# A change to a kernel

A Trainium2 kernel in Tile for eight cores. Each change is traced through the code before it is run; then its result is given, and at the end why.

## The inputs

From the reference program:

~~~python
kernel_name = 'mk_xattn_ffn_d1_seqx_r4_c6ec25'
~~~

The reference program's inputs, by name, type and shape, before any split over the cores:

~~~text
x: bfloat16 [16, 128, 256]
ctx_1024: bfloat16 [16, 128, 256]
L0_xattn_wqg: bfloat16 [256]
L0_xattn_bqg: bfloat16 [256]
L0_xattn_wkg: bfloat16 [256]
L0_xattn_bkg: bfloat16 [256]
L0_xattn_wvg: bfloat16 [256]
L0_xattn_bvg: bfloat16 [256]
L0_xattn_wql: bfloat16 [256]
L0_xattn_bql: bfloat16 [256]
L0_xattn_wkl: bfloat16 [256]
L0_xattn_bkl: bfloat16 [256]
L0_xattn_wvl: bfloat16 [256]
L0_xattn_bvl: bfloat16 [256]
L0_xattn_wp: bfloat16 [256]
L0_xattn_bp: bfloat16 [256]
L0_ffn_gate_w: bfloat16 [256, 8]
L0_ffn_w1: bfloat16 [8, 256, 1024]
L0_ffn_b1: bfloat16 [8, 1024]
L0_ffn_w2: bfloat16 [8, 1024, 256]
L0_ffn_b2: bfloat16 [8, 256]
~~~

## The kernel

This version passes the check below.

~~~python
from contextlib import ExitStack
import concourse.bass as bass
import concourse.tile as tile
from concourse import mybir
from concourse.libnrt import PhysicalAddress, get_dma_mask_from_physical, logical_to_physical_core_id
BF = mybir.dt.bfloat16
F16 = mybir.dt.float16
F32 = mybir.dt.float32
I32 = mybir.dt.int32
ALU = mybir.AluOpType
ACTF = mybir.ActivationFunctionType
AX = mybir.AxisListType
ET = mybir.EngineType
def input_shard_spec():
    ax = ("core_a", "core_b", "hbm")
    return {
        "x": (ax, None, None),
        "ctx_1024": (ax, None, None),
        "L0_ffn_w1": (None, None, "hbm"),
        "L0_ffn_b1": (None, "hbm"),
        "L0_ffn_w2": (None, "hbm", None),
    }
def kernel(tc, ins, outs):
    nc = tc.nc
    P = 128
    NW = (5, 2, 6, 8, 6, 10)
    x, ctx, out = ins["x"], ins["ctx_1024"], outs[0]
    L = lambda n: ins["L0_xattn_" + n]
    row = lambda ap: ap[:].unsqueeze(0)
    V, A, G, T, S = nc.vector, nc.scalar, nc.gpsimd, nc.tensor, nc.sync
    with (
        tc.sbuf_pool(name="const", bufs=1) as cp,
        tc.sbuf_pool(name="wk", bufs=1) as wp,
        tc.sbuf_pool(name="wgt", bufs=1) as wg,
        tc.sbuf_pool(name="hp", bufs=2) as hp,
        tc.psum_pool(name="po_", bufs=2) as pp,
        tc.manual_schedule(engines={ET.PE, ET.Activation, ET.DVE, ET.Pool, ET.SP}),
        ExitStack() as late,
    ):
        early = ExitStack()
        pa = early.enter_context(tc.psum_pool(name="pa", bufs=3))
        ph = early.enter_context(tc.psum_pool(name="ph", bufs=3))
        def bank(shape, dt, name, pool=None):
            pool = pool or pa
            return pool.tile(shape, dt, name=name, tag="bank")
        xs = wp.tile([P, 2, 256], BF, name="xs")
        cs = wp.tile([P, 2, 256], BF, name="cs")
        wq = cp.tile([P, 2, 256], BF, name="wq")
        krow = cp.tile([P, 2, 2, 256], BF, name="krow")
        brow = cp.tile([P, 2, 256], BF, name="brow")
        vv = cp.tile([5, 256], BF, name="vv")
        wpr = cp.tile([1, 256], BF, name="wpr")
        gw = cp.tile([P, 2, 8], BF, name="gw")
        b1r = cp.tile([P, 128], BF, name="b1r")
        b2r = cp.tile([P, 256], BF, name="b2r")
        w1t = [wg.tile([P, 2, 512], BF, name=f"w1_{e}") for e in range(8)]
        w2t = [wg.tile([P, 4, 256], BF, name=f"w2_{e}") for e in range(8)]
        def load_w(i):
            e = i // 2
            if i % 2 == 0:
                S.dma_start(out=w1t[e][:], in_=ins["L0_ffn_w1"][e, :, :].rearrange("(k p) f -> p k f", p=P))
            else:
                S.dma_start(out=w2t[e][:], in_=ins["L0_ffn_w2"][e, :, :].rearrange("(t p) d -> p t d", p=P))
        vrow = lambda i: vv[i:i + 1, :]
        A.preload_act_table_set("natural_log_exp_and_others")
        S.dma_start(out=xs[:], in_=x[:, :, :].rearrange("b n c -> n b c"))
        A.dma_start(out=cs[:], in_=ctx[:, :, :].rearrange("b n c -> n b c"))
        bro = lambda n: row(L(n)).to_broadcast([P, 256])
        S.dma_start(out=krow[:, 0, 0, :], in_=bro("wkg"))
        A.dma_start(out=wq[:, 0, :], in_=bro("wqg"))
        S.dma_start(out=krow[:, 0, 1, :], in_=bro("wkl"))
        A.dma_start(out=wq[:, 1, :], in_=bro("wql"))
        S.dma_start(out=gw[:], in_=ins["L0_ffn_gate_w"][:, :].rearrange("(k p) e -> p k e", p=P))
        S.dma_start(out=wpr[:], in_=row(L("wp")))
        S.dma_start(out=vrow(0), in_=row(L("bp")))
        ident = cp.tile([P, P], BF, name="ident")
        V.memset(ident[:], 0.0)
        V.memset(b1r[:], 0.0)
        V.memset(b2r[:], 0.0)
        G.affine_select(out=ident[:], in_=ident[:], compare_op=ALU.not_equal, fill=1.0, base=0, pattern=[[-1, P]], channel_multiplier=1)
        for i, n in ((0, "bqg"), (1, "bql")):
            G.dma_start(out=brow[:, i, :], in_=bro(n))
        for i, n in ((0, "bkg"), (1, "bkl")):
            G.dma_start(out=krow[:, 1, i, :], in_=bro(n))
        for i, n in ((2, "wvl"), (4, "bvl")):
            G.dma_start(out=vrow(i), in_=row(L(n)))
        load_w(0)
        for i, n in ((1, "wvg"), (3, "bvg")):
            S.dma_start(out=vrow(i), in_=row(L(n)))
        for i in range(1, 3):
            load_w(i)
        S.dma_start(out=b1r[0:32, :], in_=ins["L0_ffn_b1"][:, :].rearrange("e (t f) -> (e t) f", f=128))
        load_w(3)
        load_w(4)
        S.dma_start(out=b2r[0:8, :], in_=ins["L0_ffn_b2"][:, :])
        for i in range(5, 10):
            load_w(i)
        tri = cp.tile([P, P], BF, name="tri")
        ones = cp.tile([P, P], BF, name="ones")
        tie = cp.tile([1, 2, 8], BF, name="tie")
        epsc = cp.tile([P, 1], F32, name="epsc")
        aTb = [wp.tile([P, 4, P], BF, name=f"aTb{b}") for b in range(2)]
        V.memset(ones[:], 1.0)
        step1 = cp.tile([P, 18], F32, name="step1")
        mskp = cp.tile([P, 2, 9], BF, name="mskp")
        msk = mskp[:, :, 0:8]
        V.memset(mskp[:], 0.0)
        V.memset(step1[:], 1.0)
        V.memset(step1[:, 8:9], 0.0)
        mcs = cp.tile([P, 19], BF, name="mcs")
        V.memset(mcs[:, 0:1], 0.0)
        V.memset(epsc[:], 1e-5)
        ci = wp.tile([1, 19], I32, name="ci")
        for i, c in enumerate((1, 2, 256)):
            V.memset(ci[0:1, i:i + 1], c)
        least = cp.tile([1, 2, 8], F32, name="least")
        V.memset(least[0:1, 0, :], 1.0)
        V.memset(least[0:1, 1, :], 0.0)
        cx = wp.tile([1, 16], I32, name="cx")
        gz = cp.tile([P, 2, 2, 2, 8], BF, name="gz")
        V.memset(gz[:], 0.0)
        for b in range(2):
            V.memset(aTb[b][:], 0.0)
        ctp = bank([P, 2, 2, 128], BF, "ctp")
        xtp = bank([P, 2, 2, 128], BF, "xtp")
        warm = [bank([P, 4, 128], F32, "warm0")]
        def keep_warm(n, wide=False):
            for _ in range(n):
                if wide:
                    T.matmul(warm[-1][:], lhsT=ones[:], rhs=ones[:].unsqueeze(1).to_broadcast([P, 4, 128]), start=True, stop=True)
                else:
                    T.matmul(warm[-1][:, 0, :], lhsT=ones[:], rhs=ones[:], start=True, stop=True)
        keep_warm(NW[0], True)
        yT = wp.tile([P, 2, 768], BF, name="yT")
        yP = wp.tile([P, 2, 768], BF, name="yP")
        yr = wp.tile([P, 2, 512], BF, name="yr")
        xo = wp.tile([P, 2, 768], BF, name="xo")
        xr = wp.tile([P, 2, 768], BF, name="xr")
        yl = [wp.tile([P, 2, 256], BF, name=f"yl{i}") for i in range(7)]
        y7 = wp.tile([P, 2, 768], BF, name="y7")
        for t in yl[0:4]:
            V.memset(t[:], 0.0)
        for t in yl[4:6]:
            A.copy(out=t[:], in_=aTb[0][:].rearrange("p (k a) n -> p k (a n)", k=2))
        st = wp.tile([P, 2, 6], F32, name="st")
        mv = wp.tile([P, 2, 2], F32, name="mv")
        rs = wp.tile([P, 2], F32, name="rs")
        q0 = wp.tile([P, 2, 256], BF, name="q0")
        qq = wp.tile([P, 2, 2, 256], BF, name="qq")
        kk = [wp.tile([P, 2, 256], BF, name=f"kk{b}") for b in range(2)]
        gmean = cp.tile([P, 8], F32, name="gmean")
        gwc = cp.tile([P, 2, 8], F32, name="gwc")
        wp2 = cp.tile([P, 2], F32, name="wp2")
        xT = wp.tile([P, 2, 2, 128], BF, name="xT")
        cT = wp.tile([P, 2, 2, 128], BF, name="cT")
        colp = bank([P, 12], F32, "colp", ph)
        for b in range(2):
            V.bn_stats(out=st[:, b, :], in_=xs[:, b, :])
            V.bn_aggr(out=mv[:, b, :], in_=st[:, b, :])
            A.activation(out=rs[:, b:b + 1], in_=mv[:, b, 1:2], func=ACTF.Ln, bias=epsc[:], scale=1.0)
            A.activation(out=rs[:, b:b + 1], in_=rs[:, b:b + 1], func=ACTF.Exp, scale=-0.5)
        def mk_kk(eng, b, g):
            eng.tensor_tensor(out=kk[b][:, g, :], in0=cs[:, b, :], in1=krow[:, 0, g, :], op=ALU.mult)
        def mk_q0(b):
            V.tensor_scalar(out=q0[:, b, :], in0=xs[:, b, :], scalar1=mv[:, b, 0:1], scalar2=rs[:, b:b + 1], op0=ALU.subtract, op1=ALU.mult)
        def mk_qq(b, g):
            V.tensor_tensor(out=qq[:, b, g, :], in0=q0[:, b, :], in1=wq[:, g, :], op=ALU.mult)
        mk_kk(G, 1, 0)
        mk_kk(V, 0, 0)
        mk_q0(0)
        mk_kk(V, 0, 1)
        mk_qq(0, 0)
        mk_qq(0, 1)
        mk_q0(1)
        mk_kk(V, 1, 1)
        mk_qq(1, 0)
        for h in range(2):
            for b in range(2):
                T.transpose(ctp[:, h, b, :], cs[:, b, h * 128:(h + 1) * 128], ident[:])
        for h in range(2):
            for b in range(2):
                T.transpose(xtp[:, h, b, :], xs[:, b, h * 128:(h + 1) * 128], ident[:])
        A.copy(out=cT[:], in_=ctp[:])
        A.copy(out=xT[:], in_=xtp[:])
        scs = [bank([P, 4, 64], F32, f"sc{b}", ph) for b in range(2)]
        begun = {}
        def sc_mm(b, bq, bk, gs=(0, 1), stop=False):
            for g in gs:
                for p in range(2):
                    for u in range(2):
                        c = p * 128 + u * 64
                        lt = brow[:, g, c:c + 64] if bq else qq[:, b, g, c:c + 64]
                        rt = krow[:, 1, g, c:c + 64] if bk else kk[b][:, g, c:c + 64]
                        T.matmul(scs[b][u * 64:(u + 1) * 64, g * 2 + p, :], lhsT=lt, rhs=rt, start=(b, u) not in begun, stop=(stop and g == 1 and p == 1), skip_group_check=True)
                        begun[b, u] = True
        mxs = [wp.tile([P, 2, 4], F32, name=f"mx{b}") for b in range(2)]
        def row_max(b):
            V.tensor_reduce(out=mxs[b][:, 0, :], in_=scs[b][:], axis=AX.X, op=ALU.max)
        def neg_max(b):
            V.tensor_scalar(out=mxs[b][:, 1, :], in0=mxs[b][:, 0, :], scalar1=-1.0 / 16.0, scalar2=None, op0=ALU.mult)
        a, c = (0,), (1,)
        keep_warm(NW[1])
        sc_mm(0, True, False)
        sc_mm(0, True, True, a)
        sc_mm(0, False, False, a)
        sc_mm(0, False, True, a)
        sc_mm(0, False, False, c)
        sc_mm(0, True, True, c)
        sc_mm(0, False, True, c, stop=True)
        row_max(0)
        mk_qq(1, 1)
        sc_mm(1, True, True)
        for h in range(2):
            T.matmul(colp[:, 8 + h:9 + h], lhsT=wpr[0:1, h * 128:(h + 1) * 128], rhs=ones[0:1, 0:1], start=True, stop=True)
        for k in range(2):
            T.matmul(colp[:, 0:8], lhsT=ones[:], rhs=gw[:, k, :], start=(k == 0), stop=(k == 1))
        sc_mm(1, True, False)
        for g in range(2):
            sc_mm(1, False, True, (g,))
            sc_mm(1, False, False, (g,), stop=True)
        colb = bank([P, 2, 6], BF, "colb", pp)
        b1c = cp.tile([P, 32], F32, name="b1c")
        for h in range(2):
            T.transpose(colb[:, h, 0:5], vv[:, h * 128:(h + 1) * 128], ident[0:5, 0:5])
        keep_warm(NW[2])
        neg_max(0)
        V.tensor_scalar(out=gmean[:], in0=colp[:, 0:8], scalar1=1.0 / 256.0, scalar2=None, op0=ALU.mult)
        V.tensor_scalar(out=wp2[:], in0=colp[:, 8:10], scalar1=2.0, scalar2=None, op0=ALU.mult)
        V.tensor_tensor(out=gwc[:], in0=gw[:], in1=gmean[:].unsqueeze(1).to_broadcast([P, 2, 8]), op=ALU.subtract)
        tiei = cp.tile([1, 2, 8], F32, name="tiei")
        G.iota(tiei[:], pattern=[[0, 2], [1, 8]], base=0, channel_multiplier=0, allow_small_or_imprecise_dtypes=True)
        G.tensor_scalar(out=tie[:], in0=tiei[:], scalar1=-1e-30, scalar2=None, op0=ALU.mult)
        gh = cp.tile([P, 2, 2, 8], BF, name="gh")
        gwp = cp.tile([P, 2, 8], F32, name="gwp")
        gph = cp.tile([P, 2, 2, 8], BF, name="gph")
        G.tensor_copy(out=gh[:, 0, :, :], in_=gwc[:])
        G.tensor_tensor(out=gh[:, 1, :, :], in0=gwc[:], in1=gh[:, 0, :, :], op=ALU.subtract)
        G.tensor_tensor(out=gwp[:], in0=gwc[:], in1=wp2[:].unsqueeze(2).to_broadcast([P, 2, 8]), op=ALU.mult)
        G.tensor_copy(out=gph[:, 0, :, :], in_=gwp[:])
        G.tensor_tensor(out=gph[:, 1, :, :], in0=gwp[:], in1=gph[:, 0, :, :], op=ALU.subtract)
        for u in range(2):
            G.tensor_copy(out=gz[u * 64:(u + 1) * 64, u, :, :, :], in_=gph[u * 64:(u + 1) * 64, :, :, :])
        w64 = cp.tile([P, 2, 2, 64], BF, name="w64")
        for p in range(2):
            V.tensor_scalar(out=w64[:, :, p, :], in0=ident[:].rearrange("k (u d) -> k u d", u=2), scalar1=wp2[:, p:p + 1], scalar2=None, op0=ALU.mult)
        vT = {(g, h): wp.tile([P, 2, 128], BF, name=f"vT{g}{h}") for g in range(2) for h in range(2)}
        exs = [wp.tile([P, 4, 64], F32, name=f"ex{b}") for b in range(2)]
        sms = [wp.tile([P, 4], F32, name=f"sm{b}") for b in range(2)]
        ats = [wp.tile([P, 4, 64], BF, name=f"at{b}") for b in range(2)]
        rcs = [wp.tile([P, 4], F32, name=f"r{b}") for b in range(2)]
        vcol = cp.tile([P, 2, 6], F32, name="vcol")
        bpc = cp.tile([P, 2], BF, name="bpc")
        def recip(b, js):
            V.reciprocal(out=rcs[b][:, js], in_=sms[b][:, js])
        def norm_a(b, js):
            V.tensor_tensor(out=ats[b][:, js, :], in0=exs[b][:, js, :], in1=rcs[b][:, js].unsqueeze(2).to_broadcast([P, 2, 64]), op=ALU.mult)
        ja, jb = slice(0, 2), slice(2, 4)
        def mk_vT(eng, g, h):
            eng.tensor_scalar(out=vT[g, h][:], in0=cT[:, h, :, :], scalar1=vcol[:, h, 1 + g:2 + g], scalar2=vcol[:, h, 3 + g:4 + g], op0=ALU.mult, op1=ALU.add)
        for j in range(4):
            A.activation(out=exs[0][:, j, :], in_=scs[0][:, j, :], func=ACTF.Exp, scale=1.0 / 16.0, bias=mxs[0][:, 1, j:j + 1], accum_out=sms[0][:, j:j + 1])
        row_max(1)
        V.tensor_copy(out=vcol[:, :, 0:5], in_=colb[:, :, 0:5])
        V.tensor_copy(out=bpc[:], in_=colb[:, :, 0])
        neg_max(1)
        for j in range(4):
            A.activation(out=exs[1][:, j, :], in_=scs[1][:, j, :], func=ACTF.Exp, scale=1.0 / 16.0, bias=mxs[1][:, 1, j:j + 1], accum_out=sms[1][:, j:j + 1])
        recip(0, ja)
        mk_vT(V, 0, 0)
        norm_a(0, ja)
        recip(0, jb)
        mk_vT(V, 1, 1)
        norm_a(0, jb)
        recip(1, ja)
        norm_a(1, ja)
        recip(1, jb)
        norm_a(1, jb)
        mk_vT(G, 0, 1)
        mk_vT(G, 1, 0)
        iotap1 = cp.tile([P, 512], F16, name="iotap1")
        G.affine_select(out=tri[:], in_=ones[:], compare_op=ALU.is_ge, fill=0.0, base=0, pattern=[[1, P]], channel_multiplier=-1)
        G.iota(iotap1[:], pattern=[[1, 512]], base=1, channel_multiplier=0, allow_small_or_imprecise_dtypes=True)
        for t in (xo, xr):
            G.memset(t[:, :, 512:768], 0.0)
        zps = bank([P, 2, 8], F32, "zps", ph)
        def z_pre():
            T.matmul(zps[:], lhsT=ones[0:1, :], rhs=tie[:], start=True, stop=False, skip_group_check=True)
            for b in range(2):
                for p in range(2):
                    for l in range(2):
                        T.matmul(zps[:, b, :], lhsT=xT[:, p, b, :], rhs=gh[:, l, p, :], start=False, stop=False, skip_group_check=True)
            for p in range(2):
                for l in range(2):
                    T.matmul(zps[:], lhsT=bpc[:, p:p + 1].to_broadcast([P, P]), rhs=gh[:, l, p, :].unsqueeze(1).to_broadcast([P, 2, 8]), start=False, stop=False, skip_group_check=True)
        pos = []
        def po_pre(b):
            po = bank([P, 256], F32, f"po{b}", pp)
            T.matmul(po[:], lhsT=ident[:], rhs=xs[:, b, :], start=True, stop=False, skip_group_check=True)
            T.matmul(po[:], lhsT=ones[0:1, :], rhs=vv[0:1, :], start=False, stop=False, skip_group_check=True)
            pos.append(po)
        po_pre(0)
        po_pre(1)
        z_pre()
        keep_warm(NW[3])
        wps, whi = [None] * 2, [None] * 2
        atps = [[None] * 2 for _ in range(2)]
        def w_mm(b):
            wps[b] = bank([P, 4, 2, 8], F32, f"wps{b}")
            for j in range(4):
                for u in range(2):
                    T.matmul(wps[b][u * 64:(u + 1) * 64, j, :, :], lhsT=ats[b][:, j, :], rhs=gz[:, u, :, j % 2, :], start=(j == 0), stop=(j == 3), skip_group_check=True)
        def tr_mm(b):
            atps[b] = [bank([P, 4, 64], F32, f"atp{b}{u}", (pa, ph)[b]) for u in range(2)]
            for j in range(4):
                for u in range(2):
                    sl = slice(u * 64, (u + 1) * 64)
                    T.matmul(atps[b][u][sl, j, :], lhsT=ats[b][:, j, :], rhs=w64[:, u, j % 2, :], start=True, stop=True)
        def a_ev(b):
            if b == 0:
                A.copy(out=aTb[b][0:64, :, 0:64], in_=atps[b][0][0:64, :, :])
            else:
                V.tensor_copy(out=aTb[b][0:64, :, 0:64], in_=atps[b][0][0:64, :, :])
            A.copy(out=aTb[b][64:128, :, 64:128], in_=atps[b][1][64:128, :, :])
        def w_ev(b):
            whi[b] = wp.tile([P, 4, 8], BF, name=f"whi{b}")
            with nc.allow_low_precision(reason="sum of two fp32, rounded once"):
                V.tensor_reduce(out=whi[b][:], in_=wps[b][:].rearrange("p j l e -> p j e l"), axis=AX.X, op=ALU.add)
        def z_mm(b):
            for j in range(4):
                g, p = j // 2, j % 2
                T.matmul(zps[:, b, :], lhsT=vT[g, p][:, b, :], rhs=whi[b][:, j, :], start=False, stop=(j == 3), skip_group_check=True)
        def po_mm(b):
            for p in range(2):
                for g in range(2):
                    T.matmul(pos[b][:, p * 128:(p + 1) * 128], lhsT=vT[g, p][:, b, :], rhs=aTb[b][:, g * 2 + p, :], start=False, stop=(p == 1 and g == 1), skip_group_check=True)
        m8 = wp.tile([P, 2, 8], F32, name="m8")
        st2 = wp.tile([P, 2, 6], F32, name="st2")
        mv2 = wp.tile([P, 2, 2], F32, name="mv2")
        rs2 = wp.tile([P, 2], F32, name="rs2")
        nmr = wp.tile([P, 2], F32, name="nmr")
        xn = wp.tile([P, 2, 256], BF, name="xn")
        tr_mm(0)
        w_mm(0)
        a_ev(0)
        w_ev(0)
        tr_mm(1)
        w_mm(1)
        po_mm(0)
        a_ev(1)
        w_ev(1)
        po_mm(1)
        z_mm(0)
        z_mm(1)
        cum = bank([P, 32], F32, "cum")
        gp = bank([P, 4, 8], F32, "gp")
        warm.append(bank([P, 4, 128], F32, "warm1"))
        groups = ((1,), (2, 3), (4,), (5,), (6,), (7,))
        slot = {r: (g, i) for g, rs_ in enumerate(groups) for i, r in enumerate(rs_)}
        mine = wp.tile([P, 2, 256], BF, name="mine")
        every = [wp.tile([P, len(rs_), 512], BF, name=f"every{g}") for g, rs_ in enumerate(groups)]
        with tc.collective(replica_groups=[list(range(8))], shared_outs=[xr[:], cx[:], yr[:]] + [t[:] for t in every], sems=3 + len(groups)) as cc:
            xsem, ysem, csem = cc.sems[0:3]
            def to_peer(sem, moves):
                for arm in tc.SwitchCoreId([ET.Pool], n=128):
                    me, peer = (logical_to_physical_core_id(arm.logical ^ i, arm.node_id_4, trn_type="TRN2") for i in (0, 1))
                    pa_ = PhysicalAddress.from_phys(peer, node_id=arm.node_id_4)
                    mask = get_dma_mask_from_physical(me, peer)
                    assert bin(mask).count("1") == 16
                    for dst, src in moves:
                        cc.remote_dma(dst, src, remote_sem=sem, pid=pa_.pnc, routing_id=pa_.rid, dma_engine_mask=mask)
            V.bn_stats(out=st2[:, 0, :], in_=pos[0][:])
            V.bn_aggr(out=mv2[:, 0, :], in_=st2[:, 0, :])
            T.matmul(cum[:], lhsT=b1r[0:32, :], rhs=ident[0:32, 0:32], start=True, stop=True)
            def rstd(b):
                A.activation(out=rs2[:, b:b + 1], in_=mv2[:, b, 1:2], func=ACTF.Ln, bias=epsc[:], scale=1.0)
                A.activation(out=rs2[:, b:b + 1], in_=rs2[:, b:b + 1], func=ACTF.Exp, scale=-0.5)
            rstd(0)
            for b in range(2):
                V.max(out=m8[:, b, :], in_=zps[:, b, :])
            for b in range(2):
                V.tensor_scalar(out=mskp[:, b, 0:8], in0=zps[:, b, :], scalar1=m8[:, b, 1:2], scalar2=None, op0=ALU.is_ge)
            V.tensor_tensor_scan(out=mcs[:, 1:19], data0=step1[:], data1=mskp[:].rearrange("p b e -> p (b e)"), initial=0.0, op0=ALU.mult, op1=ALU.add)
            def norm_x(b):
                V.scalar_tensor_tensor(out=nmr[:, b:b + 1], in0=mv2[:, b, 0:1], scalar=-1.0, in1=rs2[:, b:b + 1], op0=ALU.mult, op1=ALU.mult)
                A.activation(out=xn[:, b, :], in_=pos[b][:], func=ACTF.Identity, scale=rs2[:, b:b + 1], bias=nmr[:, b:b + 1])
            norm_x(0)
            A.copy(out=b1c[:], in_=cum[:])
            V.bn_stats(out=st2[:, 1, :], in_=pos[1][:])
            keep_warm(NW[4])
            for b in range(2):
                T.matmul(gp[:, 1 + b, :], lhsT=tri[:], rhs=mskp[:, b, 0:8], start=(b == 0), stop=False, skip_group_check=True)
            T.matmul(gp[:, 2, :], lhsT=ones[:], rhs=mskp[:, 0, 0:8], start=False, stop=False, skip_group_check=True)
            for b in range(2):
                T.matmul(gp[:, 1:4, :], lhsT=ones[:], rhs=mcs[:, 9 * b:9 * b + 8].unsqueeze(1).to_broadcast([P, 3, 8]), start=False, stop=False, skip_group_check=True)
            for b in range(2):
                T.matmul(gp[:, 0, :], lhsT=ones[:], rhs=mskp[:, b, 0:8], start=False, stop=(b == 1), skip_group_check=True)
            keep_warm(NW[5])
            pm = wp.tile([P, 2, 8], F32, name="pm")
            V.tensor_tensor(out=pm[:], in0=gp[:, 1:3, :], in1=msk, op=ALU.mult)
            V.bn_aggr(out=mv2[:, 1, :], in_=st2[:, 1, :])
            rstd(1)
            G.memset(yl[6][:], 0.0)
            g8 = wp.tile([P, 2, 8], F32, name="g8")
            for b in range(2):
                V.max(out=g8[:, b, :], in_=pm[:, b, :])
            V.scalar_tensor_tensor(out=ci[0:1, 3:19].rearrange("p (a e) -> p a e", a=2), in0=gp[0:1, 0:4:3, :], scalar=512.0, in1=least[:], op0=ALU.min, op1=ALU.max)
            to_peer(csem, [(cx[:], ci[0:1, 3:19])])
            gate = wp.tile([1, 2, 8], I32, name="gate")
            S.dma_start(out=gate[:, 0, :], in_=ci[0:1, 11:19])
            load_w(10)
            load_w(11)
            pc = [[wp.tile([P, 512], BF, name=f"p{c}_{b}") for b in range(2)] for c in range(2)]
            for b in range(2):
                for c in range(2):
                    V.tensor_scalar(out=pc[c][b][:], in0=iotap1[:], scalar1=g8[:, b, c:c + 1], scalar2=None, op0=ALU.is_equal)
                    if (b, c) == (0, 0):
                        norm_x(1)
            A.preload_act_table(ACTF.Gelu)
            og = wp.tile([P, 2, 8], F32, name="og")
            s1 = wp.tile([P, 2], F32, name="s1")
            sg = wp.tile([P, 2], F32, name="sg")
            pb = wp.tile([P, 512], BF, name="pb")
            V.tensor_tensor(out=pb[:], in0=pc[0][1][:], in1=pc[1][1][:], op=ALU.add)
            cst, regs = {}, {0: {}, 1: {}}
            base = {0: 0, 1: 8}
            why = "counts of 256 tokens, each expert at most once per token"
            engs = (("pe", T, ET.PE), ("act", A, ET.Activation), ("dve", V, ET.DVE))
            def load_counts(own, key, eng, et):
                if key == "dve":
                    src = ci[0:1, 0:19] if own == 0 else cx[0:1, 0:16]
                    _, v = nc.values_load_multi_w_load_instructions(src, engines=[et], min_val=0, max_val=512, skip_runtime_bounds_check_because="clamped to 512")
                    offs[own, key], v = v[-8:], [nc.s_assert_within(i, 1, 256, skip_runtime_bounds_check_because=why) for i in v[:-8]]
                else:
                    src = ci[0:1, 0:11] if own == 0 else cx[0:1, 0:8]
                    _, v = nc.values_load_multi_w_load_instructions(src, engines=[et], min_val=1, max_val=256, skip_runtime_bounds_check_because=why)
                if own == 0:
                    cst[key], v = v[0:3], v[3:]
                r1, r2, r256 = cst[key]
                un = (r1, r1)
                shp = [[(r1, n), un if key == "pe" else (r256, r2), un, un] for n in v]
                sets = [(key, base[own], shp)]
                if key == "pe":
                    sets.append(("pe0", base[own] + 16, [[(0, n), un, un, un] for n in v]))
                if key == "act":
                    sets.append((key + "1", base[own] + 16, [[(r1, n), un, un, un] for n in v]))
                for k, b0, sh in sets:
                    rg = regs[own][k] = [eng.shape_register(b0 + i) for i in range(8)]
                    for i in (0, 1):
                        eng.move_shape(rg[4 * i:4 * i + 4], sh[4 * i:4 * i + 4])
            offs = {}
            def load_offs(own, key, et):
                src = ci[0:1, 11:19] if own == 0 else cx[0:1, 8:16]
                _, v = nc.values_load_multi_w_load_instructions(src, engines=[et], min_val=0, max_val=512, skip_runtime_bounds_check_because="clamped to 512")
                offs[own, key] = v
            for i in (1, 2):
                load_counts(0, *engs[i])
            for b in range(2):
                V.scalar_tensor_tensor(out=og[:, b, :], in0=zps[:, b, :], scalar=m8[:, b, 0:1], in1=pm[:, b, :], op0=ALU.is_ge, op1=ALU.mult)
            cc.wait_inc(csem, 16, acquire=[cx[:]])
            load_counts(1, *engs[1])
            dz = wp.tile([P, 2], F32, name="dz")
            G.tensor_tensor(out=dz[:], in0=m8[:, :, 0], in1=m8[:, :, 1], op=ALU.subtract)
            G.tensor_tensor(out=dz[:], in0=dz[:], in1=rs2[:], op=ALU.mult)
            G.memset(y7[:, :, 256:512], 0.0)
            th = wp.tile([P, 2], F32, name="th")
            wsl = wp.tile([P, 2, 2], F32, name="wsl")
            ths = wp.tile([P, 2], F32, name="ths")
            dg = [[wp.tile([P, P], BF, name=f"dg{c}{b}") for b in range(2)] for c in range(2)]
            hTs, pws, ys, xls = {}, {}, {}, {}
            NO = 2
            seq = [(0, e) for e in range(NO)] + [(1, e) for e in range(8)] + [(0, e) for e in range(NO, 8)]
            PL = NO + 7
            def prep(v):
                o, e = seq[v]
                if e == 0:
                    xls[v] = (xo, xr)[o]
                    return
                xls[v] = hp.tile([P, 2, 256], BF, name="xl", bufs=6)
                V.tensor_copy(out=xls[v][:], in_=(xo, xr)[o][:, :, bass.ds(offs[o, "dve"][e], 256)])
            def fc1(v):
                o, e = seq[v]
                hTs[v] = hp.tile([P, 4, 256], BF, name="hT", bufs=4)
                rp, ra = regs[o]["pe"][e], regs[o]["act"][e]
                for f2 in range(2):
                    hb = bank([P, 2, 256], F32, "hb", eps[f2])
                    for i in range(2):
                        f = 2 * f2 + i
                        c = e * 4 + f
                        if f2 == 0:
                            T.matmul(hb[:, i, :].shape_from_register(rp), lhsT=b1r[:], rhs=ident[:, c:c + 1].to_broadcast([P, 256]).shape_from_register(regs[o]["pe0"][e]),
                                     start=(i == 0), stop=False, skip_group_check=True)
                        for k in range(2):
                            T.matmul(hb[:, i, :].shape_from_register(rp), lhsT=w1t[e][:, k, f * 128:(f + 1) * 128],
                                     rhs=xls[v][:, k, 0:256].shape_from_register(rp), start=(f2 == 1 and i == 0 and k == 0), stop=(k == 1), skip_group_check=True)
                    if f2 == 0:
                        A.activation(out=hTs[v][:, 0:2, :].shape_from_register(ra), in_=hb[:].shape_from_register(ra), func=ACTF.Gelu)
                    else:
                        r1 = regs[o]["act1"][e]
                        for i in range(2):
                            A.activation(out=hTs[v][:, 2 + i, :].shape_from_register(r1), in_=hb[:, i, :].shape_from_register(r1), func=ACTF.Gelu, bias=b1c[:, e * 4 + 2 + i:e * 4 + 3 + i])
            def fc2(v):
                o, e = seq[v]
                rp, rd = regs[o]["pe"][e], regs[o]["dve"][e]
                yb = bank([P, 2, 256], F32, "yb", eps[v % 2])
                if o == 0:
                    for k in range(2):
                        T.matmul(yb[:, k, :].shape_from_register(rp), lhsT=b2r[:, k * 128:(k + 1) * 128], rhs=ident[:, e:e + 1].to_broadcast([P, 256]).shape_from_register(regs[o]["pe0"][e]),
                                 start=(k == 0), stop=False, skip_group_check=True)
                for f in range(4):
                    for k in range(2):
                        T.matmul(yb[:, k, :].shape_from_register(rp), lhsT=w2t[e][:, f, k * 128:(k + 1) * 128],
                                 rhs=hTs[v][:, f, :].shape_from_register(rp), start=(o == 1 and f == 0 and k == 0), stop=(f == 3), skip_group_check=True)
                V.tensor_copy(out=yl[6 if v == 14 else v % 6][:].shape_from_register(rd), in_=yb[:].shape_from_register(rd))
            def put(v):
                o, e = seq[v]
                eng, key = (V, "dve") if v > PL - 3 else (G, "pool")
                eng.tensor_copy(out=(y7 if v == 15 else (yT, yP)[o])[:, :, bass.ds(offs[o, key][e], 256)], in_=yl[6 if v == 14 else v % 6][:])
            def ptp(q):
                pt = bank([P, 256], F32, "ptp", eps[(q + 1) % 2])
                for b in range(2):
                    for c in range(2):
                        T.matmul(pt[:, b * 128:(b + 1) * 128], lhsT=pc[c][b][:, q * 128:(q + 1) * 128], rhs=dg[c][b][:], start=(b == 0 and c == 0), stop=(c == 1), skip_group_check=True)
                pws[q] = wp.tile([P, 256], BF, name=f"pw{q}")
                A.copy(out=pws[q][:], in_=pt[:])
            yps = {}
            def y_ev(q):
                ys[q] = wp.tile([P, 256], BF, name=f"y{q}")
                if q == 2:
                    V.tensor_copy(out=ys[q][:], in_=yps[q][:])
                else:
                    A.copy(out=ys[q][:], in_=yps[q][:])
            def trans_r(q):
                yps[q] = y01[:, q, :] if q < 2 else bank([P, 256], F32, "yp", eps[q % 2])
                for k in range(2):
                    T.matmul(yps[q][:, k * 128:(k + 1) * 128], lhsT=yr[:, k, q * 128:(q + 1) * 128], rhs=ident[:], start=(q != 1 and k == 0), stop=False, skip_group_check=True)
            def trans(q, y=yT):
                for k in range(2):
                    T.matmul(yps[q][:, k * 128:(k + 1) * 128], lhsT=y[:, k, q * 128:(q + 1) * 128], rhs=ident[:], start=False, stop=(k == 1 and (q == 1 or y is y7)), skip_group_check=True)
            def comb_mm(q, bs=(0, 1)):
                for b in bs:
                    T.matmul(pos[b][:], lhsT=pws[q][:, b * 128:(b + 1) * 128], rhs=ys[q][:], start=False, stop=(q == 3), skip_group_check=True)
            load_offs(0, "pool", ET.Pool)
            gx = [[bank([P, 256], F32, f"gx{i}{k}", (ph, pa)[i]) for k in range(2)] for i in range(2)]
            for n, (b, p) in enumerate(((0, pc[0][0]), (0, pc[1][0]), (1, pb))):
                if n == 2:
                    load_counts(0, *engs[0])
                for i in range(2):
                    for k in range(2):
                        T.matmul(gx[i][k][:], lhsT=xn[:, b, k * 128:(k + 1) * 128], rhs=p[:, i * 256:(i + 1) * 256], start=(n == 0), stop=(n == 2))
            load_counts(1, *engs[0])
            for i in range(2):
                V.tensor_copy(out=xo[:, 0, i * 256:(i + 1) * 256], in_=gx[i][0][:])
                A.copy(out=xo[:, 1, i * 256:(i + 1) * 256], in_=gx[i][1][:])
            A.activation(out=th[:], in_=dz[:], func=ACTF.Tanh, scale=0.5)
            early.close()
            eps = [late.enter_context(tc.psum_pool(name=f"ep{i}", bufs=3)) for i in range(2)]
            S.dma_start(out=gate[:, 1, :], in_=xo[0:1, 1, 496:512].bitcast(I32))
            for i in range(12, 16):
                load_w(i)
            prep(0)
            fc1(0)
            to_peer(xsem, [(xr[:, k, 0:512], xo[:, k, 0:512]) for k in range(2)])
            cc.wait_inc(xsem, 32, acquire=[xr[:]])
            load_offs(1, "pool", ET.Pool)
            load_counts(1, *engs[2])
            prep(1)
            V.tensor_reduce(out=s1[:], in_=og[:], axis=AX.X, op=ALU.max)
            V.tensor_tensor(out=sg[:], in0=s1[:], in1=g8[:, :, 0], op=ALU.is_equal)
            G.memset(yT[:, :, 256:512], 0.0)
            G.tensor_scalar(out=sg[:], in0=sg[:], scalar1=2.0, scalar2=1.0, op0=ALU.mult, op1=ALU.subtract)
            G.tensor_tensor(out=ths[:], in0=th[:], in1=sg[:], op=ALU.mult)
            for c in range(2):
                G.tensor_scalar(out=wsl[:, :, c], in0=ths[:], scalar1=0.5 - c, scalar2=0.5, op0=ALU.mult, op1=ALU.add)
            for v in (2, 3, 4):
                prep(v)
            ahead = {PL - 1: PL + 1, PL: PL + 1}
            nxt = 1
            for v in range(16):
                while nxt <= min(15, ahead.get(v, v + 2)):
                    fc1(nxt)
                    nxt += 1
                if v == 15:
                    y01 = bank([P, 2, 256], F32, "y01", eps[0])
                    for q in range(2):
                        trans_r(q)
                if v == 15:
                    put(14)
                fc2(v)
                if v < 12:
                    put(v)
                if v + 5 < 16:
                    prep(v + 5)
                if v < 2:
                    for b in range(2):
                        V.tensor_scalar(out=dg[v][b][:], in0=ident[:], scalar1=wsl[:, b, v:v + 1], scalar2=None, op0=ALU.mult)
                if 12 < v < 15:
                    put(v - 1)
                if v == 15:
                    put(15)
                    for q in (2, 3):
                        trans_r(q)
                    for q in range(4):
                        trans(q)
                    for q in range(2):
                        y_ev(q)
                if 3 < v < 8:
                    ptp(v - 4)
                if v == PL:
                    to_peer(ysem, [(yr[:, k, :], yP[:, k, 0:512]) for k in range(2)])
                    cc.wait_inc(ysem, 32, acquire=[yr[:]])
            for q in (2, 3):
                trans(q, y7)
            for q in (2, 3):
                y_ev(q)
            for q in range(2):
                comb_mm(q)
            for b in range(2):
                for q in (2, 3):
                    comb_mm(q, (b,))
            V.tensor_copy(out=mine[:, 0, :], in_=pos[0][:])
            A.copy(out=mine[:, 1, :], in_=pos[1][:])
            for arm in tc.SwitchCoreId([ET.Pool, ET.SP, ET.Activation], n=128):
                r = arm.logical % 8
                phys = [logical_to_physical_core_id(arm.logical - r + i, arm.node_id_4, trn_type="TRN2") for i in range(8)]
                if r == 0:
                    far = {0: 0, 4: 1, 6: 2, 2: 4}
                    gs = sorted(enumerate(groups), key=lambda t: (far[(phys[t[1][0]] ^ phys[0]) & 6] + 2 * (t[1][0] & 1) * (phys[t[1][0]] // 2 != phys[0] // 2), t[1]))
                    for g, rs_ in gs:
                        cc.wait_inc(cc.sems[3 + g], sum(bin(get_dma_mask_from_physical(phys[i], phys[0])).count("1") for i in rs_), acquire=[every[g][:]])
                    S.dma_start(out=out[0:2, :, :].rearrange("b n c -> n b c"), in_=mine[:])
                    for n, (g, rs_) in enumerate(gs):
                        (A, S)[n % 2].dma_start(out=out[2 * rs_[0]:2 * rs_[-1] + 2, :, :].rearrange("q n c -> n q c"),
                                                in_=every[g][:].rearrange("p r (b c) -> p (r b) c", b=2))
                else:
                    pa_ = PhysicalAddress.from_phys(phys[0], node_id=arm.node_id_4)
                    g, i = slot[r]
                    cc.remote_dma(every[g][:, i, :], mine[:].rearrange("p b c -> p (b c)"), remote_sem=cc.sems[3 + g], pid=pa_.pnc, routing_id=pa_.rid,
                                  dma_engine_mask=get_dma_mask_from_physical(phys[r], phys[0]))
~~~

## The check

Each version is built for the chip and then run in the instruction-level simulator with its race detector on. The run must end, and the outputs must be finite and agree with the reference within bounds. A version can fail by a data race, a semaphore race, a deadlock, NaN or inf, wrong values, a read of memory that it has not written, or a refusal by the build. The simulator fills memory that was never written with NaN and refuses most reads of bytes that still belong to an earlier tile. Tile gives a tile its slot at its first write; tiles of one tag take their slots in the order in which the code first writes them, while other ready work may be reordered; a deadlock over slots is found when the kernel is built.

## Change 1, to the kernel above

~~~diff
--- before.py
+++ after.py
@@ -137,7 +137,7 @@
         xo = wp.tile([P, 2, 768], BF, name="xo")
         xr = wp.tile([P, 2, 768], BF, name="xr")
         yl = [wp.tile([P, 2, 256], BF, name=f"yl{i}") for i in range(7)]
-        y7 = wp.tile([P, 2, 768], BF, name="y7")
+        y7 = wp.tile([P, 2, 512], BF, name="y7")
         for t in yl[0:4]:
             V.memset(t[:], 0.0)
         for t in yl[4:6]:
@@ -426,7 +426,7 @@
             why = "counts of 256 tokens, each expert at most once per token"
             engs = (("pe", T, ET.PE), ("act", A, ET.Activation), ("dve", V, ET.DVE))
             def load_counts(own, key, eng, et):
-                if key == "dve":
+                if key == "dve" or (key, own) == ("pe", 0):
                     src = ci[0:1, 0:19] if own == 0 else cx[0:1, 0:16]
                     _, v = nc.values_load_multi_w_load_instructions(src, engines=[et], min_val=0, max_val=512, skip_runtime_bounds_check_because="clamped to 512")
                     offs[own, key], v = v[-8:], [nc.s_assert_within(i, 1, 256, skip_runtime_bounds_check_because=why) for i in v[:-8]]
@@ -441,7 +441,7 @@
                 sets = [(key, base[own], shp)]
                 if key == "pe":
                     sets.append(("pe0", base[own] + 16, [[(0, n), un, un, un] for n in v]))
-                if key == "act":
+                if key == "act" or (key, own) == ("dve", 0):
                     sets.append((key + "1", base[own] + 16, [[(r1, n), un, un, un] for n in v]))
                 for k, b0, sh in sets:
                     rg = regs[own][k] = [eng.shape_register(b0 + i) for i in range(8)]
@@ -461,13 +461,13 @@
             dz = wp.tile([P, 2], F32, name="dz")
             G.tensor_tensor(out=dz[:], in0=m8[:, :, 0], in1=m8[:, :, 1], op=ALU.subtract)
             G.tensor_tensor(out=dz[:], in0=dz[:], in1=rs2[:], op=ALU.mult)
-            G.memset(y7[:, :, 256:512], 0.0)
+            G.memset(y7[:, :, 0:256], 0.0)
             th = wp.tile([P, 2], F32, name="th")
             wsl = wp.tile([P, 2, 2], F32, name="wsl")
             ths = wp.tile([P, 2], F32, name="ths")
             dg = [[wp.tile([P, P], BF, name=f"dg{c}{b}") for b in range(2)] for c in range(2)]
             hTs, pws, ys, xls = {}, {}, {}, {}
-            NO = 2
+            NO = 3
             seq = [(0, e) for e in range(NO)] + [(1, e) for e in range(8)] + [(0, e) for e in range(NO, 8)]
             PL = NO + 7
             def prep(v):
@@ -501,20 +501,26 @@
             def fc2(v):
                 o, e = seq[v]
                 rp, rd = regs[o]["pe"][e], regs[o]["dve"][e]
-                yb = bank([P, 2, 256], F32, "yb", eps[v % 2])
+                yb = bank([P, 2, 256], F32, "yb", eps[v % 2]) if v < 15 else [bank([P, 256], F32, f"yb{k}", eps[k]) for k in range(2)]
+                ybk = lambda k: yb[k][:] if v == 15 else yb[:, k, :]
                 if o == 0:
                     for k in range(2):
-                        T.matmul(yb[:, k, :].shape_from_register(rp), lhsT=b2r[:, k * 128:(k + 1) * 128], rhs=ident[:, e:e + 1].to_broadcast([P, 256]).shape_from_register(regs[o]["pe0"][e]),
-                                 start=(k == 0), stop=False, skip_group_check=True)
+                        T.matmul(ybk(k).shape_from_register(rp), lhsT=b2r[:, k * 128:(k + 1) * 128], rhs=ident[:, e:e + 1].to_broadcast([P, 256]).shape_from_register(regs[o]["pe0"][e]),
+                                 start=(k == 0 or v == 15), stop=False, skip_group_check=True)
                 for f in range(4):
                     for k in range(2):
-                        T.matmul(yb[:, k, :].shape_from_register(rp), lhsT=w2t[e][:, f, k * 128:(k + 1) * 128],
+                        T.matmul(ybk(k).shape_from_register(rp), lhsT=w2t[e][:, f, k * 128:(k + 1) * 128],
                                  rhs=hTs[v][:, f, :].shape_from_register(rp), start=(o == 1 and f == 0 and k == 0), stop=(f == 3), skip_group_check=True)
-                V.tensor_copy(out=yl[6 if v == 14 else v % 6][:].shape_from_register(rd), in_=yb[:].shape_from_register(rd))
+                if v == 15:
+                    rd, ra = regs[0]["dve1"][e], regs[0]["act1"][e]
+                    V.tensor_copy(out=y7[:, 0, 256:512].shape_from_register(rd), in_=yb[0][:].shape_from_register(rd))
+                    A.activation(out=y7[:, 1, 256:512].shape_from_register(ra), in_=yb[1][:].shape_from_register(ra), func=ACTF.Copy)
+                else:
+                    V.tensor_copy(out=yl[6 if v == 14 else v % 6][:].shape_from_register(rd), in_=yb[:].shape_from_register(rd))
             def put(v):
                 o, e = seq[v]
                 eng, key = (V, "dve") if v > PL - 3 else (G, "pool")
-                eng.tensor_copy(out=(y7 if v == 15 else (yT, yP)[o])[:, :, bass.ds(offs[o, key][e], 256)], in_=yl[6 if v == 14 else v % 6][:])
+                eng.tensor_copy(out=(yT, yP)[o][:, :, bass.ds(offs[o, key][e], 256)], in_=yl[6 if v == 14 else v % 6][:])
             def ptp(q):
                 pt = bank([P, 256], F32, "ptp", eps[(q + 1) % 2])
                 for b in range(2):
@@ -535,7 +541,8 @@
                     T.matmul(yps[q][:, k * 128:(k + 1) * 128], lhsT=yr[:, k, q * 128:(q + 1) * 128], rhs=ident[:], start=(q != 1 and k == 0), stop=False, skip_group_check=True)
             def trans(q, y=yT):
                 for k in range(2):
-                    T.matmul(yps[q][:, k * 128:(k + 1) * 128], lhsT=y[:, k, q * 128:(q + 1) * 128], rhs=ident[:], start=False, stop=(k == 1 and (q == 1 or y is y7)), skip_group_check=True)
+                    rows = y[:, k, q * 128:(q + 1) * 128] if y is yT else y[:, k, bass.ds(off7 + (q - 2) * 128, 128)]
+                    T.matmul(yps[q][:, k * 128:(k + 1) * 128], lhsT=rows, rhs=ident[:], start=False, stop=(k == 1 and (q == 1 or y is y7)), skip_group_check=True)
             def comb_mm(q, bs=(0, 1)):
                 for b in bs:
                     T.matmul(pos[b][:], lhsT=pws[q][:, b * 128:(b + 1) * 128], rhs=ys[q][:], start=False, stop=(q == 3), skip_group_check=True)
@@ -581,9 +588,8 @@
                     nxt += 1
                 if v == 15:
                     y01 = bank([P, 2, 256], F32, "y01", eps[0])
-                    for q in range(2):
+                    for q in range(4):
                         trans_r(q)
-                if v == 15:
                     put(14)
                 fc2(v)
                 if v < 12:
@@ -596,9 +602,6 @@
                 if 12 < v < 15:
                     put(v - 1)
                 if v == 15:
-                    put(15)
-                    for q in (2, 3):
-                        trans_r(q)
                     for q in range(4):
                         trans(q)
                     for q in range(2):
@@ -608,6 +611,7 @@
                 if v == PL:
                     to_peer(ysem, [(yr[:, k, :], yP[:, k, 0:512]) for k in range(2)])
                     cc.wait_inc(ysem, 32, acquire=[yr[:]])
+            off7 = nc.s_assert_within(512 - offs[0, "pe"][7], 0, 256, skip_runtime_bounds_check_because=why)
             for q in (2, 3):
                 trans(q, y7)
             for q in (2, 3):
~~~

### Trace

**Step 1. The hunks.**
- `y7` shrinks from [P,2,768] to [P,2,512] BF.
- `load_counts` takes the 19-value path for ("pe", 0) too, which creates `offs[0,"pe"]`.
- A second shape set `dve1` is built for ("dve", 0) at base 16.
- The Pool memset of `y7` moves from columns 256:512 to 0:256.
- `NO` goes from 2 to 3, so `seq` and `PL` (9 to 10) change.
- `fc2(15)` uses two one-bank tiles, `yb0` in eps[0] and `yb1` in eps[1]. DVE and ACT write `y7[:, k, 256:512]` from them.
- `put` loses its `y7` branch.
- `trans` with `y7` reads a stationary operand at a register offset.
- `trans_r(2)` and `trans_r(3)` move ahead of `fc2(15)`, and `put(15)` goes.
- `off7` is formed on PE after the loop.

**Step 2. Does the longer PE load unpack correctly?** The source is `ci[0:1, 0:19]`: constants at 0..2, counts at 3..10, offsets at 11..18. `v[-8:]` gives the offsets and `v[:-8]` leaves 11 values. `cst[key], v = v[0:3], v[3:]` then leaves eight counts. For own 1, PE takes the else branch with `cx[0:1, 0:8]`, and `base[1]` is 8. The bytes come from one DVE instruction writing `ci[0:1, 3:19]` and from three memsets, all earlier. `offs[0, "pe"]` is set by `load_counts(0, *engs[0])` inside the gx loop, before `off7` uses it. The DVE path already loads 19 and then 16 values, while PE loads 19 and then 8.

**Step 3. Do the shape registers overlap?** DVE has own 0 at 0..7, own 1 at 8..15 and `dve1` at 16..23. `dve1` exists for own 0 only, and `fc2(15)` reads `regs[0]["dve1"][7]`. ACT has `act1` for own 0 at 16..23. Both shapes are [(1,n),(1,1),(1,1),(1,1)], which suits the flat 256-column views `y7[:, k, 256:512]` and `yb[k][:]`. Nothing is shared.

**Step 4. What does NO = 3 do to the sequence?** v=0,1,2 are own experts 0,1,2; v=3..10 are peer experts 0..7; v=11..15 are own experts 3..7. So v=14 is still expert 6 and v=15 expert 7.
- Puts: v=0..11 follow their `fc2`; `12 < v < 15` gives put(12) at 13 and put(13) at 14; put(14) runs at 15. None is lost.
- Engine: `v > PL - 3` means v≥8 on DVE with `offs[o,"dve"]`, loaded for both owners. Pool handles v≤7 with `offs[o,"pool"]`, also loaded for both.
- Exchange: at v=10, put(10) precedes `to_peer(ysem, ...)`, so all eight peer blocks are in `yP`. Each block is 256 wide and each count at most 256, so columns 0:512 are covered.
- Expert 0 of the peer is now v=3. Its `prep` returns `xr`, which fc1(3) reads at v=1, after `cc.wait_inc(xsem, 32, acquire=[xr[:]])`.
- `xl` tiles: v=1,2,4,5,6,7 fill six slots. prep(8), at v=3, needs the slot of v=1, whose fc1 was issued before fc2(0).

**Step 5. The look-ahead.** `ahead` = {9: 11, 10: 11}. At v=9 fc1(11) is issued, at v=10 none, at v=11 fc1(12) and fc1(13). `hT` has four slots: fc1(13) needs the slot of v=9, and fc2(9) is already on the PE queue. The hb banks are released by ACT gelus that depend only on earlier PE work. No cycle forms here.

**Step 6. Can the PSUM slots at v=15 deadlock?** Order of first writes in eps[0], three slots: hb14, yb12, hb15, yb14, y01, yp2, yb0. y01 takes over from yb12, yp2 from hb15, yb0 from yb14. The releases are a DVE copy in fc2(12), the gelu of fc1(15), and the DVE copy in fc2(14). In eps[1]: hb14, hb15, yb13, yp3, yb1; yp3 follows hb14 and yb1 follows hb15. Every releasing reader waits only on PE instructions issued earlier. DVE meets put(14) before the copy of yb0, and put(14) needs only `yl[6]`. Final live sets are y01, yp2, yb0 and yp3, yb1, so both pools fit.

**Step 7. Are the accumulation bits right?** In `fc2(15)` the bias matmul has `start=(k == 0 or v == 15)`, so each new bank is cleared by its own first matmul. Expert 7 has o=0, so the W2 matmuls have start False and add. yp2 and yp3 start in `trans_r` at k=0; y01 starts at q=0 only, and q=1 uses disjoint columns of the cleared bank. The Trainium skill says on its PSUM page that a starting matmul clears bits for its whole bank and written quadrants. No later start enters these banks, since `trans` uses start False everywhere.

**Step 8. Are the two evacuations legal?** DVE reads `yb[0]` and ACT reads `yb[1]`, which are different banks, and both write bf16 to SBUF at disjoint rows of `y7`. Copy needs no new table: the Trainium skill's ScalarE page names it as filler in every set, and `A.copy` already runs between Gelus.

**Step 9. Does the shifted read select the right columns?** Top-2 over 256 tokens gives 512 entries, so offset7 = 512 − n7 and `off7` = n7, within 0..256. Result column j (256..511) reads y7 index j − 256 + n7 = 256 + (j − offset7). For j = offset7 this is 256, expert 7's first column. For j = 511 it is 255 + n7, the last written. For j below offset7 it falls in 0..255, which Pool zeroed.
- With n7 = 60: q=2 reads 60..187, q=3 reads 188..315. Columns 0..255 are zero and 256..315 are written.
- With n7 = 256: the reads are 256..511, all written, ending at the tile's edge.
- The asserted range bounds q=3 at 256 + 128 + 128 = 512, the row length.

No unwritten column is reached.

**Step 10. Does `yT` still hold zeros where expert 7 is added?** put(14) writes 256 columns from `yl[6]`, which is memset once and used only by v=14, so columns past n6 are zero. Earlier blocks end no later than offset6+256. Past that point the Pool memset of `yT[:, :, 256:512]` stands, issued before any put. An empty expert 6 would leave one stray column from the clamp to 1, but the diff does not alter that write or its addition.

**Step 11. Order of the final reads.** `trans(q)` waits for put(14); the `y7` transposes wait for the DVE and ACT writes and the early Pool memset, all tracked through the tile. The dynamic ranges 0:384 and 128:512 overlap those writes, so the dependencies are drawn. `trans_r` for all q follows the `ysem` acquire at v=10. `y_ev(2)` and `y_ev(3)` remain after the `y7` transposes.

**Step 12. Is the dynamic operand legal?** `off7` comes from registers loaded for PE and is used on PE only. Partitions come from dim 0, and the 128 columns have unit step at bf16 alignment. The builder's handling of `512 - offs[0, "pe"][7]` and of a register offset on lhsT is not in the printed lines; it remains a small build risk.

**Step 13. Weighing.** No ordering, slot, bit or coverage fault was found. The riskiest new access is the `y7` read at `bass.ds(off7 + (q - 2) * 128, 128)`; it is closed by `G.memset(y7[:, :, 0:256], 0.0)` together with the count-shaped writes at 256. The forecast is a pass, with a build refusal of the dynamic stationary operand as the main remainder.

Verdict before the run: it passes the check (chance of passing: 83 in 100).

### Result

The version passed the check.

## Why change 1 passed

A near version read memory that it had not written, or went out of bounds:

~~~text
concourse.bass_interp.WorkerFailure: Worker process crashed during simulation: 4 (exit code 1)
Worker 4 raised RuntimeError: Attempt to read data for psum tensor yb1_2028 (id: 79) accessed memory that's potentially conflicting with
- hb_1609 (line 45, id: 60)
~~~

From that version to this one (the hunks that bear on the fault; 2 others are left out):

~~~diff
--- before.py
+++ after.py
@@ -442,5 +442,5 @@
                 if key == "pe":
                     sets.append(("pe0", base[own] + 16, [[(0, n), un, un, un] for n in v]))
-                if key == "act":
+                if key == "act" or (key, own) == ("dve", 0):
                     sets.append((key + "1", base[own] + 16, [[(r1, n), un, un, un] for n in v]))
                 for k, b0, sh in sets:
@@ -462,5 +462,5 @@
             G.tensor_tensor(out=dz[:], in0=m8[:, :, 0], in1=m8[:, :, 1], op=ALU.subtract)
             G.tensor_tensor(out=dz[:], in0=dz[:], in1=rs2[:], op=ALU.mult)
-            G.memset(y7[:, :, 256:512], 0.0)
+            G.memset(y7[:, :, 0:256], 0.0)
             th = wp.tile([P, 2], F32, name="th")
             wsl = wp.tile([P, 2, 2], F32, name="wsl")
@@ -513,6 +513,7 @@
                                  rhs=hTs[v][:, f, :].shape_from_register(rp), start=(o == 1 and f == 0 and k == 0), stop=(f == 3), skip_group_check=True)
                 if v == 15:
-                    for (eng, key), k in zip(((V.tensor_copy, "dve"), (A.copy, "act")), range(2)):
-                        eng(out=y7[:, k, bass.ds(offs[0, key][e], 256)], in_=yb[k][:, 0:256])
+                    rd, ra = regs[0]["dve1"][e], regs[0]["act1"][e]
+                    V.tensor_copy(out=y7[:, 0, 256:512].shape_from_register(rd), in_=yb[0][:].shape_from_register(rd))
+                    A.activation(out=y7[:, 1, 256:512].shape_from_register(ra), in_=yb[1][:].shape_from_register(ra), func=ACTF.Copy)
                 else:
                     V.tensor_copy(out=yl[6 if v == 14 else v % 6][:].shape_from_register(rd), in_=yb[:].shape_from_register(rd))
@@ -541,5 +542,6 @@
             def trans(q, y=yT):
                 for k in range(2):
-                    T.matmul(yps[q][:, k * 128:(k + 1) * 128], lhsT=y[:, k, q * 128:(q + 1) * 128], rhs=ident[:], start=False, stop=(k == 1 and (q == 1 or y is y7)), skip_group_check=True)
+                    rows = y[:, k, q * 128:(q + 1) * 128] if y is yT else y[:, k, bass.ds(off7 + (q - 2) * 128, 128)]
+                    T.matmul(yps[q][:, k * 128:(k + 1) * 128], lhsT=rows, rhs=ident[:], start=False, stop=(k == 1 and (q == 1 or y is y7)), skip_group_check=True)
             def comb_mm(q, bs=(0, 1)):
                 for b in bs:
@@ -610,4 +612,5 @@
                     to_peer(ysem, [(yr[:, k, :], yP[:, k, 0:512]) for k in range(2)])
                     cc.wait_inc(ysem, 32, acquire=[yr[:]])
+            off7 = nc.s_assert_within(512 - offs[0, "pe"][7], 0, 256, skip_runtime_bounds_check_because=why)
             for q in (2, 3):
                 trans(q, y7)
~~~

The fragile place is the evacuation of expert 7's result at v=15. The matmuls into `yb[k]` run under `rp`, so they write only n7 columns of each 256-column tile; the remaining columns of the slot still hold what an earlier tile left.

The near version copied `in_=yb[k][:, 0:256]`, all 256 columns. Its message names `yb1_2028` as read while conflicting with `hb_1609`. That is the ACT copy (k=1), and the old tile is an `hb` that held the slot earlier and wrote more than n7 columns. The `hb` of fc1(15) does not fit: it serves the same expert under the same `rp`, so `yb1` overwrites every column that it wrote in this half of the bank. `yb0` was read just as widely, but the message does not name it.

The deciding rule comes from the check's text and the message: the simulator refuses most reads of bytes that still belong to an earlier tile, this copy's among them. This version reads under `rd` and `ra`, from `regs[0]["dve1"][e]` and `regs[0]["act1"][e]`. Both are built from the same count as `rp`, so a read ends where the writes end. The starting kernel had the same protection in `in_=yb[:].shape_from_register(rd)`.

A short write leaves the rest of `y7` unset. The block therefore sits at column 256, Pool zeroes 0:256, and `off7` = n7 starts a 256-column window that ends at 255 + n7, the last column written.

On a chip. No chip run of this version is shown, and a pass in the simulator leaves that open.

The trace in hindsight. The forecast was right. Step 9 decided it for `y7`: its columns recount correctly, 60..187 and 188..315 for n7 = 60. Steps 3 and 8 passed over the decisive PSUM point: neither says that the matmuls fill only n7 columns of `yb` or compares that with the reads.

Step 6 is false in "Every releasing reader waits only on PE instructions issued earlier": the copy in fc2(12) rewrites `yl[0]`, which Pool reads in put(6). It is also false in "put(14) needs only `yl[6]`": it writes `yT`, written earlier by Pool. Step 5's "depend only on earlier PE work" omits `b1c`, from an ACT copy. No cycle follows from any of them.

The result settles step 12's doubt about the build. Step 11's tracking rested on builder behaviour not printed.

To carry over. When a change replaces the evacuation of a PSUM tile filled through shape registers, check that the new read covers no more columns than the matmuls wrote. Then check that the destination columns the shorter copy leaves out are zeroed, lie outside every later read, or were written before and feed only columns that a later write covers or nobody reads, as the stale ends of `yl[0]` to `yl[5]` do through `put`.
